# A change to a kernel

A Trainium2 kernel in raw Bass. Each change is traced through the code before it is run; then its result is given, and at the end why.

## The inputs

From the reference program:

~~~python
kernel_name = 'mk_xattn_ffn_d1_seqx_r2_861f9f'
~~~

The reference program's inputs, by name, type and shape:

~~~text
x: float32 [2, 2048, 512]
ctx_1024: float32 [2, 77, 512]
L0_xattn_Wq: float32 [512, 512]
L0_xattn_bq: float32 [512]
L0_xattn_Wk: float32 [512, 512]
L0_xattn_bk: float32 [512]
L0_xattn_Wv: float32 [512, 512]
L0_xattn_bv: float32 [512]
L0_xattn_Wo: float32 [512, 512]
L0_xattn_bo: float32 [512]
L0_ffn_w_gate: float32 [1408, 512]
L0_ffn_w_up: float32 [1408, 512]
L0_ffn_w_down: float32 [512, 1408]
~~~

## The kernel

This version passes the check below. Parts that the changes do not touch are left out, as marked.

~~~python
from collections import namedtuple
from contextlib import ExitStack
import numpy as np
import concourse.bass as bass
from concourse import mybir
F32 = mybir.dt.float32
F32R = mybir.dt.float32r
BF16 = mybir.dt.bfloat16
I16 = mybir.dt.int16
ACT = mybir.ActivationFunctionType
ALU = mybir.AluOpType
AX = mybir.AxisListType
P = 128
B, SEQ, E = 2, 2048, 512
CTX = 77
HEADS, HD = 16, 32
FF = 1408
EC = E // P
FC = FF // P
T = B * SEQ // P
# ... lines 21 to 36 left out
BLK = 16
# ... lines 38 to 42 left out
ULP_SHIFT = 2.0 ** 22
ULP_FLOOR = 1.5 * ULP_SHIFT
RING = 5
GU_N = 352
GU = FF // GU_N
HQ_GROUPS = [(0, 4), (4, 8), (8, FC)]
SC = FC + EC
SB = SC * P // BLK
def valid(t):
    return not isinstance(t, int) or 0 <= t < T
def reached(value):
    return not isinstance(value, int) or value > 0
# ... lines 55 to 60 left out
        self.cols = slice(lo, hi)
        self.blocks = slice(lo and lo // BLK, hi and hi // BLK)
ALL = Part()
class Quant:
    def __init__(self, ctx, nc, name, n):
        nb = n // BLK
        sb = lambda s, shape, dt=F32: ctx.enter_context(nc.sbuf_tensor(f"{name}_{s}", shape, dt))
        sem = lambda s: ctx.enter_context(nc.semaphore(f"{name}_{s}"))
        self.amax, self.scale = sb("amax", [P, nb]), sb("scale", [P, nb])
        self.inv, self.ninv = sb("inv", [P, nb]), sb("ninv", [P, nb])
        self.z, self.magic = sb("z", [P, n]), sb("magic", [P, n], BF16)
        self.amax_ready, self.scale_ready = sem("amax_ready"), sem("scale_ready")
        self.inv_ready, self.ninv_ready = sem("inv_ready"), sem("ninv_ready")
        self.z_ready, self.shifted_ready = sem("z_ready"), sem("shifted_ready")
        self.magic_ready, self.sum_ready, self.grid_ready = sem("magic_ready"), sem("sum_ready"), sem("grid_ready")
    def block_max(self, v, src, part=ALL):
        v.tensor_reduce(self.amax[:, part.blocks], blocks(src[:, part.cols]), AX.X, ALU.max,
                        apply_absolute_value=True).then_inc(self.amax_ready, 1)
    def block_scale(self, v, done, factor=1.0 / QMAX, part=ALL):
        v.wait_ge(self.amax_ready, done)
        v.tensor_scalar(self.scale[:, part.blocks], self.amax[:, part.blocks], factor, TINY,
                        ALU.mult, ALU.max).then_inc(self.scale_ready, 1)
    def invert(self, v, done, part=ALL):
        v.wait_ge(self.scale_ready, done)
        v.reciprocal(self.inv[:, part.blocks], self.scale[:, part.blocks]).then_inc(self.inv_ready, 1)
    def negate(self, v, done, factor=1.0, part=ALL):
        v.wait_ge(self.inv_ready, done)
        v.tensor_scalar(self.ninv[:, part.blocks], self.inv[:, part.blocks], factor, -TIES_DOWN,
                        ALU.mult, ALU.mult).then_inc(self.ninv_ready, 1)
    def divide(self, v, done, src, part=ALL):
        v.wait_ge(self.ninv_ready, done)
        v.tensor_tensor(blocks(self.z[:, part.cols]), blocks(src[:, part.cols]), bcast(self.ninv[:, part.blocks], BLK),
                        ALU.mult).then_inc(self.z_ready, 1)
    def shift(self, s, done, part=ALL):
        s.wait_ge(self.z_ready, done)
        s.activation(self.magic[:, part.cols], self.z[:, part.cols], ACT.Copy, scale=ULP_SHIFT).then_inc(self.shifted_ready, 1)
    def make_magic(self, v, done, part=ALL):
        v.wait_ge(self.shifted_ready, done)
        magic = self.magic[:, part.cols].bitcast(I16)
        v.tensor_scalar(magic, magic, EXP_MASK, HALF_BIT, ALU.bitwise_and, ALU.bitwise_or).then_inc(self.magic_ready, 1)
    def add_magic(self, v, done, part=ALL):
        v.wait_ge(self.magic_ready, done)
        v.scalar_tensor_tensor(out=self.z[:, part.cols], in0=self.magic[:, part.cols], scalar=ULP_FLOOR,
                               in1=self.z[:, part.cols], op0=ALU.max, op1=ALU.add).then_inc(self.sum_ready, 1)
    def take_magic(self, v, done, part=ALL):
        v.wait_ge(self.sum_ready, done)
        v.scalar_tensor_tensor(out=self.z[:, part.cols], in0=self.magic[:, part.cols], scalar=ULP_FLOOR,
                               in1=self.z[:, part.cols], op0=ALU.max, op1=ALU.subtract).then_inc(self.grid_ready, 1)
    def rescale(self, v, done, out, part=ALL):
        v.wait_ge(self.grid_ready, done)
# ... lines 111 to 123 left out
class Setup:
    def __init__(self, nc):
        with ExitStack() as sctx:
            def row(*tiles):
                sctx.enter_context(nc.sbuf_tensor(f"kept_{tiles[0][0]}", [P, KEPT], F32))
                made = [sctx.enter_context(nc.sbuf_tensor(name, shape, F32)) for name, shape in tiles]
                used = sum(int(np.prod(shape[1:])) for _, shape in tiles)
                sctx.enter_context(nc.sbuf_tensor(f"left_{tiles[0][0]}", [P, ROOM - used], F32))
# ... lines 132 to 136 left out
class Shared:
    def __init__(self, ctx, nc):
        sb = lambda name, shape, dt=F32: ctx.enter_context(nc.sbuf_tensor(name, shape, dt))
        self.setup = Setup(nc)
        self.wguh, self.wgul = sb("wguh", [P, EC, 2 * FF], F32R), sb("wgul", [P, EC, 2 * FF], F32R)
# ... lines 142 to 148 left out
        self.quant = Quant(ctx, nc, "quant", E)
        self.xn_ps = ctx.enter_context(nc.psum_tensor("xn_ps", [P, 512], F32))
        self.x1_stored, self.wd_stored = ctx.enter_context(nc.semaphore("x1_stored")), ctx.enter_context(nc.semaphore("wd_stored"))
GU_PIECES = 2 * FC
PIECES = GU_PIECES + FC
class FfnInput:
    def __init__(self, ctx, nc, k):
        sb = lambda name, shape: ctx.enter_context(nc.sbuf_tensor(name, shape, F32))
        sem = lambda name: ctx.enter_context(nc.semaphore(name))
        self.k, self.quant = k, k.quant
# ... lines 159 to 165 left out
        self.xqT_done, self.xqh_ready, self.xql_ready = sem("xqT_done"), sem("xqh_ready"), sem("xql_ready")
# ... lines 167 to 172 left out
    def norm_stats(self, dve, t):
        dve.wait_ge(self.x1_loaded, 16 * (t + 1))
        dve.bn_stats(self.stats[:], self.x1(t)).then_inc(self.stats_ready, 1)
        dve.wait_ge(self.stats_ready, 1)
        dve.wait_ge(self.stats_ready, t + 1)
        dve.bn_aggr(self.mv[:], self.stats[:]).then_inc(self.mv_ready, 1)
    def scalars(self, pool, t):
        pool.wait_ge(self.mv_ready, t + 1)
        pool.tensor_tensor(self.nmean[:], self.mv[:, 0:1], self.k.minus_one[:], ALU.mult).then_inc(self.nmean_ready, 1)
        pool.tensor_tensor(self.veps[:], self.mv[:, 1:2], self.k.eps[:], ALU.add).then_inc(self.veps_ready, 1)
        pool.wait_ge(self.veps_ready, t + 1)
        if reached(t):
            pool.wait_ge(self.quant.ninv_ready, PIECES + t)
        pool.tensor_tensor(self.rstd[:], self.veps[:], self.k.half_neg[:], ALU.pow).then_inc(self.rstd_ready, 1)
        pool.wait_ge(self.rstd_ready, t + 1)
        pool.tensor_tensor(self.rstd_q[:], self.rstd[:], self.k.over_qmax[:], ALU.mult).then_inc(self.rstd_q_ready, 1)
    def centre(self, act, t):
        act.wait_ge(self.nmean_ready, t + 1)
        act.wait_ge(self.x1_loaded, 16 * (t + 1))
        if reached(t):
            act.wait_ge(self.quant.z_ready, PIECES + t)
        act.activation(self.k.xn[:], self.x1(t), ACT.Identity, bias=self.nmean[:, 0:1], scale=1.0).then_inc(self.xc_ready, 1)
    def block_max(self, dve, t):
        dve.wait_ge(self.xc_ready, t + 1)
        self.quant.block_max(dve, self.k.xn[:])
    def invert(self, dve, t):
        dve.wait_ge(self.rstd_q_ready, t + 1)
        self.quant.block_scale(dve, PIECES + t + 1, factor=self.rstd_q[:, 0:1])
        self.quant.invert(dve, PIECES + t + 1)
# ... lines 202 to 207 stand in the diff
        self.quant.rescale(dve, PIECES + t + 1, self.k.w_q[:]).then_inc(self.xq_ready, 1)
    def transpose(self, pe, t):
        pe.wait_ge(self.xq_ready, t + 1)
        if reached(t):
            pe.wait_ge(self.xql_ready, t)
        for c in range(EC):
            last = pe.transpose(self.k.xn_ps[:, c * P:(c + 1) * P], self.k.w_q[:, c * P:(c + 1) * P], self.k.ident[:])
        last.then_inc(self.xqT_done, 1)
    def high(self, act, t):
        act.wait_ge(self.xqT_done, t + 1)
        act.activation(self.k.xnh[:].rearrange("p c k -> p (c k)"), self.k.xn_ps[:], ACT.Copy).then_inc(self.xqh_ready, 1)
    def low(self, dve, t):
        dve.wait_ge(self.xqh_ready, t + 1)
        dve.tensor_tensor(self.k.xnl[:].rearrange("p c k -> p (c k)"), self.k.xn_ps[:],
                          self.k.xnh[:].rearrange("p c k -> p (c k)").bitcast(F32), ALU.subtract).then_inc(self.xql_ready, 1)
Parts = namedtuple("Parts", "sp pool pe act dve")
Over = namedtuple("Over", "q_done q_taken probsT_taken att_ready wo_done x1_ready xb_ready")
def attention(nc, keep, k, f, x, ctx_in, Wq, bq, Wk, bk, Wv, bv, Wo, bo, w_gate, w_up, w_down, x1_dram, wd_dram):
    with ExitStack() as ctx:
        sb = lambda name, shape, dt=F32: ctx.enter_context(nc.sbuf_tensor(name, shape, dt))
        ps = lambda name, shape: ctx.enter_context(nc.psum_tensor(name, shape, F32))
        sem = lambda name: keep.enter_context(nc.semaphore(name))
# ... lines 230 to 240 left out
        xin, xn, xnh, xnl, w_q, wquant, xn_ps = k.xin, k.xn, k.xnh, k.xnl, k.w_q, k.quant, k.xn_ps
# ... lines 242 to 305 left out
        def first_input(a, *tiles):
            return isinstance(a, int) and a - T + 1 in (tiles or (0, 1))
        def sp_part(sp):
# ... lines 309 to 317 left out
            def load_piece(n):
                if n >= 2:
                    sp.wait_ge(wquant.z_ready, n - 1)
# ... lines 321 to 330 left out
            def store_piece(n):
# ... lines 332 to 336 left out
                sp.dma_start(wd_dram[:, :, c, :], wd_out[:, c % 2].bitcast(F32)).then_inc(wd_stored, 16)
# ... lines 338 to 350 left out
            sp.dma_start(bv_all[:], bv.rearrange("(a n) -> a n", a=1).to_broadcast(bv_all.shape)).then_inc(bv_loaded, 16)
            sp.dma_start(bo_all[:], bo.rearrange("(a n) -> a n", a=1).to_broadcast(bo_all.shape)).then_inc(rows_loaded, 16)
# ... lines 353 to 368 left out
            for t in range(T):
                if t + 4 < PIECES:
# ... lines 371 to 376 left out
                if GU_PIECES <= t + 3 < PIECES:
                    store_piece(t + 3)
        def pool_part(pool):
# ... lines 380 to 389 left out
            def divide_piece(n):
                wquant.divide(pool, n + 1, w_in[:, n % 2, :])
# ... lines 392 to 395 left out
            def iteration(a, n, down=None):
# ... lines 397 to 399 left out
                if valid(a + 2):
# ... lines 401 to 426 left out
            row_scale(2)
            divide_piece(2)
            add_bias(1)
# ... lines 430 to 436 stand in the diff
                return max(0, min(n - EC, EC)) + max(0, n - 3 * EC)
            def weight_transposed(i):
                for d in range(EC):
# ... lines 440 to 488 left out
            def transpose_piece(n):
                pe.wait_ge(wq_ready, n + 1)
                if isinstance(n, int):
# ... lines 492 to 496 left out
                for c in range(4):
                    last = pe.transpose(xn_ps[:, c * P:(c + 1) * P], w_q[:, c * P:(c + 1) * P], ident[:])
# ... lines 499 to 515 left out
            def transpose_xn(t):
                pe.wait_ge(xn_ready, t + 1)
                if not isinstance(t, int) or t >= 2:
                    pe.wait_ge(wl_ready, t + 1 if not isinstance(t, int) else min(t + 1, PIECES))
                elif t == 1:
                    pe.wait_ge(wl_ready, 1)
                for c in range(EC):
                    last = pe.transpose(xn_ps[:, c * P:(c + 1) * P], xn[:, c * P:(c + 1) * P], ident[:])
# ... lines 524 to 566 left out
            def iteration(a, n, down=None):
# ... lines 568 to 579 left out
                if isinstance(a, int) and a == T:
                    first_gate(pe, 0)
                if isinstance(a, int) and a == T + 1:
                    first_gate(pe, 1)
                if valid(a - 2):
                    project_out(a - 2)
                if valid(a):
                    scores(a)
                if valid(a - 1):
                    probs_v(a - 1)
                if isinstance(a, int) and a == T:
# ... lines 591 to 593 left out
                if first_input(a, 0):
                    pe.wait_ge(wl_ready, PIECES)
# ... lines 596 to 613 left out
        def act_part(act):
            def att_high(t):
# ... lines 616 to 618 left out
                act.activation(ath[:].rearrange("p c k -> p (c k)"), w_ps[:], ACT.Copy).then_inc(ath_ready, 1)
            def q_copy(t):
# ... lines 621 to 623 left out
                act.activation(q[:], q_ps[:], ACT.Copy).then_inc(q_copied, 1)
            def piece_high(n, down):
                act.wait_ge(wT_done, n + 1)
                if down:
                    c = n - GU_PIECES
                    if isinstance(c, int) and c >= 2:
                        act.wait_ge(wd_stored, 16 * (c - 1))
                    if not isinstance(c, int):
                        act.wait_ge(wd_stored, 16 * (c - 1))
                    dst = wd_out[:, c % 2, 0, :].rearrange("p (c k) -> p c k", k=P)
                else:
                    dst = k.wguh[:, :, bass.ds(n * P, P)]
                act.activation(dst, xn_ps[:].rearrange("p (c k) -> p c k", k=P), ACT.Copy).then_inc(wh_ready, 1)
            def probs_copy(t):
                if reached(t):
                    act.wait_ge(pv_done, 2 * t)
                for bank in range(S_BANKS):
                    n0, n1 = 4 * bank, min(4 * bank + 4, 2 * PV_CHUNKS)
                    act.wait_ge(pT_done, S_BANKS * t + bank + 1)
                    act.activation(probsT[:, n0:n1, :].rearrange("p c k -> p (c k)"), s_ps[:, bank, 0:(n1 - n0) * P],
                                   ACT.Copy).then_inc(pT_ready, 1)
            def xn_high(t):
# ... lines 646 to 648 left out
                act.activation(xnh[:].rearrange("p c k -> p (c k)"), xn_ps[:], ACT.Copy).then_inc(xnh_ready, 1)
            def exps(t):
                if reached(t):
                    act.wait_ge(pT_done, S_BANKS * t)
                for bank in range(S_BANKS):
                    act.wait_ge(nsmax_ready, S_BANKS * t + bank + 1)
                    heads = range(bank * S_HEADS, min((bank + 1) * S_HEADS, HEADS))
                    for h in heads:
                        o = (h % S_HEADS) * CTX
                        last = act.activation(probs[:, h * CTX:(h + 1) * CTX], s_ps[:, bank, o:o + CTX], ACT.Exp,
                                              bias=nsmax[:, h:h + 1], scale=SCALE)
                    last.then_inc(probs_ready, 1)
            def iteration(a, n, down=None):
                down = n >= GU_PIECES if isinstance(n, int) else down
                if first_input(a, 0):
                    act.wait_ge(xnT_done, T)
# ... lines 665 to 670 stand in the diff
                    att_high(a - 2)
                if valid(a - 1):
# ... lines 673 to 679 stand in the diff
                if valid(a):
                    exps(a)
                if piece(n):
                    piece_high(n, down)
                if first_input(a, 0):
                    act.wait_ge(q_done, T)
                    f.high(act, 0)
            def weight_high(i):
                for n in range(i * EC, (i + 1) * EC):
                    act.wait_ge(wt_done, n + 1)
                    act.activation((wkt, wqh, wvt, woh)[i][:, n % EC, :], tp[:, n % TP, :], ACT.Copy).then_inc(wth_ready, 1)
# ... lines 691 to 693 left out
            wquant.shift(act, 1)
# ... lines 695 to 697 left out
            wquant.shift(act, 2)
# ... lines 699 to 702 left out
            wquant.shift(act, 3)
            piece_high(2, False)
            run(act, iteration, 1)
        def dve_part(dve):
            def att_low(t):
# ... lines 708 to 710 left out
                dve.tensor_tensor(atl[:].rearrange("p c k -> p (c k)"), w_ps[:],
                                  ath[:].rearrange("p c k -> p (c k)").bitcast(F32), ALU.subtract).then_inc(atl_ready, 1)
# ... lines 713 to 717 left out
            def xn_low(t):
                dve.wait_ge(xnh_ready, t + 1)
                dve.tensor_tensor(xnl[:].rearrange("p c k -> p (c k)"), xn_ps[:],
                                  xnh[:].rearrange("p c k -> p (c k)").bitcast(F32), ALU.subtract).then_inc(xnl_ready, 1)
# ... lines 722 to 749 left out
            def norm_stats(t):
                dve.wait_ge(x_loaded, 16 * (t + 1))
                dve.bn_stats(stats[:], xin[:, t % RING, :]).then_inc(stats_ready, 1)
                dve.wait_ge(stats_ready, 1)
                dve.wait_ge(stats_ready, t + 1)
                dve.bn_aggr(mv[:], stats[:]).then_inc(mv_ready, 1)
            def norm_apply(t):
# ... lines 757 to 759 left out
                dve.tensor_scalar(xn[:], xin[:, t % RING, :], mv[:, 0:1], rstd[:, 0:1],
                                  ALU.subtract, ALU.mult).then_inc(xn_ready, 1)
            def piece_low(n, down):
                dve.wait_ge(wh_ready, n + 1)
                if down:
                    c = n - GU_PIECES
                    high, low = (wd_out[:, c % 2, i, :].rearrange("p (c k) -> p c k", k=P) for i in range(2))
                else:
                    high, low = (w[:, :, bass.ds(n * P, P)] for w in (k.wguh, k.wgul))
                dve.tensor_tensor(low, xn_ps[:].rearrange("p (c k) -> p c k", k=P), high.bitcast(F32),
                                  ALU.subtract).then_inc(wl_ready, 1)
            def iteration(a, n, down=None):
                down = n >= GU_PIECES if isinstance(n, int) else down
                w = w_in[:, n % 2, :]
                u = a - T + 1
# ... lines 775 to 785 stand in the diff
                    wquant.block_scale(dve, n + 1)
                    wquant.invert(dve, n + 1)
                    wquant.negate(dve, n + 1)
                if valid(a):
                    q_bias(a)
# ... lines 791 to 799 stand in the diff
                    wquant.take_magic(dve, n + 1)
                if first_input(a):
                    wquant.take_magic(dve, PIECES + u + 1)
                if valid(a - 2):
                    residual(a - 2)
                if first_input(a):
                    if u == 0:
                        dve.wait_ge(wT_done, PIECES)
                    f.rescale(dve, u)
                if valid(a):
# ... lines 810 to 816 stand in the diff
                if valid(a + 2):
                    norm_apply(a + 2)
                if piece(n):
                    piece_low(n, down)
                if first_input(a, 0):
                    f.low(dve, 0)
# ... lines 823 to 847 left out
            def weight_low(i):
                hi, lo = ((wqh, wql), (woh, wol))[i // 2]
                for n in range(i * EC, (i + 1) * EC):
                    dve.wait_ge(wth_ready, n + 1)
                    dve.tensor_tensor(lo[:, n % EC, :], tp[:, n % TP, :], hi[:, n % EC, :].bitcast(F32),
                                      ALU.subtract).then_inc(wtl_ready, 1)
            def piece_scales(n):
                dve.wait_ge(piece_loaded, 16 * (n + 1))
                wquant.block_max(dve, w_in[:, n % 2, :])
# ... lines 857 to 859 left out
                wquant.invert(dve, n + 1)
                wquant.negate(dve, n + 1)
            def piece_rounded(n):
                wquant.make_magic(dve, n + 1)
                wquant.add_magic(dve, n + 1)
# ... lines 865 to 867 left out
            norm_stats(0)
# ... lines 869 to 872 left out
            norm_stats(1)
# ... lines 874 to 884 left out
            norm_stats(2)
# ... lines 886 to 893 left out
        over = Over(q_done, q_ready, pT_ready, att_ready, wo_done, x1_ready, xb_ready)
        return Parts(sp_part, pool_part, pe_part, act_part, dve_part), over
def feed_forward(nc, keep, k, f, over, x1_dram, wd_dram, st_dram, out):
    with ExitStack() as ctx:
        sb = lambda name, shape, dt=F32: ctx.enter_context(nc.sbuf_tensor(name, shape, dt))
        sem = lambda name: keep.enter_context(nc.semaphore(name))
# ... lines 900 to 902 left out
        wd = sb("wd", [P, 2, FC, E], F32R)
        hqf = sb("hqf", [P, FC, P])
        hqh, hql = sb("hqh", [P, FC, P], F32R), sb("hql", [P, FC, P], F32R)
        y = sb("y", [P, 2, E])
        hquant = Quant(ctx, nc, "hquant", FF)
        hg = sb("hg", [P, FF], BF16)
        hgt = sb("hgt", [P, FC, P], BF16)
        xgt = sb("xgt", [P, EC, P], BF16)
        xf = k.w_q[:].rearrange("p (c k) -> p c k", k=P)
        scale_cols = sb("scale_cols", [P, SB])
        scale_rows = sb("scale_rows", [SB, P])
        scale_wide = sb("scale_wide", [P, SC, P])
# ... lines 915 to 919 left out
        wd_loaded = sem("wd_loaded")
        xqh, xql, xquant = k.xnh, k.xnl, k.quant
        gate_done, up_done, silu_ready, hid_ready = (sem(n) for n in ("gate_done", "up_done", "silu_ready", "hid_ready"))
# ... lines 923 to 928 stand in the diff
        down_done, y_ready, y_stored = sem("down_done"), sem("y_ready"), sem("y_stored")
        x1_t = x1_dram.rearrange("(t p) d -> t p d", p=P)
        out_t = out.rearrange("b (t p) d -> (b t) p d", p=P)
        NG = len(HQ_GROUPS)
        END = T - 1
        lasth, lastl = (w[:, 0, 0:FF].rearrange("p (c k) -> p c k", k=P) for w in (k.wguh, k.wgul))
        FIRST_PART, LAST_PART = Part(None, 2 * GU_N), Part(2 * GU_N, None)
        def looped(t):
# ... lines 937 to 942 stand in the diff
            return isinstance(t, int) and t == END - 1
        LOOP_FROM, LOOP_TO = 4, T - 2
        MID = HQ_GROUPS[1][1]
        penh, penl = (w[:, 1, 0:FF].rearrange("p (c k) -> p c k", k=P) for w in (k.wguh, k.wgul))
        def high_of(t):
            return lasth if is_end(t) else penh if is_pen(t) else hqh[:]
        def low_of(t):
            return lastl if is_end(t) else penl if is_pen(t) else hql[:]
# ... lines 951 to 959 left out
        def attention_over(eng):
            eng.wait_ge(over.wo_done, T)
            eng.wait_ge(over.x1_ready, T)
            eng.wait_ge(over.xb_ready, T)
            eng.wait_ge(k.wd_stored, 16 * FC)
            eng.wait_ge(k.x1_stored, 16 * T)
        def first_gate(pe, c):
            if c == 0:
                pe.wait_ge(f.xqh_ready, 1)
                pe.wait_ge(f.xql_ready, 1)
# ... lines 970 to 972 left out
            cols = slice(c * GU_N, (c + 1) * GU_N)
            split_matmuls(pe, g_ps[:, c, 0:GU_N], [
                (xqh[:, d, :], xql[:, d, :], k.wguh[:, d, cols], k.wgul[:, d, cols]) for d in range(EC)
            ]).then_inc(gate_done, 1)
        def first_up(pe):
            cols = slice(FF, FF + GU_N)
            split_matmuls(pe, u_ps[:, 0, 0:GU_N], [
                (xqh[:, d, :], xql[:, d, :], k.wguh[:, d, cols], k.wgul[:, d, cols]) for d in range(EC)
            ]).then_inc(up_done, 1)
        def sp_part(sp):
            def store(t):
                sp.wait_ge(y_ready, t + 1)
                if reached(t):
                    sp.wait_ge(y_stored, 16 * t)
# ... lines 987 to 992 stand in the diff
                if reached(t):
                    sp.wait_ge(hqf_ready, t)
                sp.dma_start_transpose(hgt[:], hg[:]).then_inc(hgt_loaded, 16)
# ... lines 996 to 1013 stand in the diff
                    if a - 3 + RING < T:
                        f.load(sp, a - 3 + RING, x1_t[a - 3 + RING])
                if looped(a - 1):
# ... lines 1017 to 1053 stand in the diff
                pe.wait_ge(last_ready, 1 if g == 0 else 2)
                if g < 2:
                    pe.wait_ge(rows_ready, END)
                else:
                    pe.wait_ge(lastl_ready, g - 1)
                c0, c1 = HQ_GROUPS[g]
                for c in range(c0, c1):
                    transposed = pe.transpose(hq_ps[:, g % 2, c - c0, :], hquant.z[:, c * P:(c + 1) * P], ident[:])
                transposed.then_inc(lastT_done, 1)
            def down(t, c0=0, c1=FC):
                if c0 == 0:
                    if is_pen(t) or is_end(t):
                        pe.wait_ge(hid_ready, GU * T)
# ... lines 1067 to 1073 stand in the diff
                        pe.wait_ge(hql_ready, t + 1)
                high, low, total = high_of(t), low_of(t), sum_of(t)
                for g, (first, end) in enumerate(HQ_GROUPS):
                    for c in range(max(first, c0), min(end, c1)):
                        if is_end(t) and c == first:
                            pe.wait_ge(lasth_ready, g + 1)
                            pe.wait_ge(lastl_ready, g + 1)
                        pe.matmul(total, high[:, c, :], wd[:, 0, c, :], start=(c == 0), stop=False)
                        pe.matmul(total, high[:, c, :], wd[:, 1, c, :], start=False, stop=False)
                        summed = pe.matmul(total, low[:, c, :], wd[:, 0, c, :], start=False, stop=(c == FC - 1))
                if c1 == FC:
                    summed.then_inc(down_done, 1)
            def iteration(a):
                if valid(a) and reached(a):
                    gate(a, 0)
                    up(a, 0)
                if looped(a - 1):
                    scales_transposed(a - 1)
                if valid(a):
# ... lines 1093 to 1104 stand in the diff
            run(pe, iteration)
            last_transposed(0)
            down(END - 1, 0, MID)
            last_transposed(1)
            last_transposed(2)
            down(END - 1, MID, FC)
            down(END)
        def act_part(act):
            def silu_of_gate(t, c):
                if not reached(GU * t + c):
                    act.wait_ge(over.q_done, T)
                act.wait_ge(gate_done, GU * t + c + 1)
                if reached(GU * t + c - 1):
                    act.wait_ge(hid_ready, GU * t + c - 1)
# ... lines 1119 to 1134 stand in the diff
                    act.wait_ge(rows_stored, 16 * t)
                act.activation(scale_rows[:], hq_ps[0:SB, 0, 0, :], ACT.Copy).then_inc(rows_ready, 1)
            def hq_high(t):
                act.wait_ge(hqf_ready, t + 1)
                if is_pen(t):
# ... lines 1140 to 1145 stand in the diff
                c0, c1 = HQ_GROUPS[g]
# ... lines 1147 to 1171 stand in the diff
                    hquant.shift(act, T, FIRST_PART)
                if valid(a):
# ... lines 1174 to 1182 stand in the diff
            hquant.shift(act, T + 1, LAST_PART)
            last_high(1)
            last_high(2)
        def dve_part(dve):
            def gate_times_up(t, c):
                if not reached(GU * t + c):
                    dve.wait_ge(over.q_done, T)
                dve.wait_ge(silu_ready, GU * t + c + 1)
                dve.wait_ge(up_done, GU * t + c + 1)
                dve.tensor_tensor(hid[:, c * GU_N:(c + 1) * GU_N], u_ps[:, c % 2, 0:GU_N], silu[:, c % 2, :],
                                  ALU.mult).then_inc(hid_ready, 1)
            def grid(t):
                dve.wait_ge(hquant.sum_ready, t + 1)
                if reached(t):
                    dve.wait_ge(hgt_loaded, 16 * t)
                dve.scalar_tensor_tensor(out=hg[:], in0=hquant.magic[:], scalar=ULP_FLOOR, in1=hquant.z[:],
                                         op0=ALU.max, op1=ALU.subtract).then_inc(hquant.grid_ready, 1)
            def hq_full(t):
                dve.wait_ge(hgt_loaded, 16 * (t + 1))
                dve.wait_ge(wide_loaded, 16 * (P // BLK) * (t + 1))
                dve.tensor_tensor(hqf[:], hgt[:], scale_wide[:, 0:FC, :], ALU.mult).then_inc(hqf_ready, 1)
            def hq_low(t):
                dve.wait_ge(hqh_ready, t + 1)
                dve.tensor_tensor(low_of(t), hqf[:], high_of(t).bitcast(F32), ALU.subtract).then_inc(hql_ready, 1)
            def last_low(g):
                dve.wait_ge(lasth_ready, g + 1)
                c0, c1 = HQ_GROUPS[g]
                dve.tensor_tensor(lastl[:, c0:c1, :], hq_ps[:, g % 2, 0:c1 - c0, :], lasth[:, c0:c1, :].bitcast(F32),
                                  ALU.subtract).then_inc(lastl_ready, 1)
            def divide_last(part, done):
                hquant.block_scale(dve, done, part=part)
                hquant.invert(dve, done, part=part)
                hquant.negate(dve, done, part=part)
                hquant.divide(dve, done, hid[:], part)
            def round_last(part, done):
                hquant.make_magic(dve, done, part)
                hquant.add_magic(dve, done, part)
                hquant.take_magic(dve, done, part)
                hquant.rescale(dve, done, hquant.z[:], part).then_inc(last_ready, 1)
            def add_residual(t):
                dve.wait_ge(down_done, t + 1)
# ... lines 1224 to 1242 stand in the diff
                    if reached(a - 1):
                        dve.wait_ge(cols_ready, a - 1)
                    hquant.block_scale(dve, done)
                    hquant.invert(dve, done)
                    hquant.negate(dve, done)
                    hquant.divide(dve, done, hid[:])
                if looped(a - 2):
# ... lines 1250 to 1282 stand in the diff
                    hquant.block_max(dve, hid[:], FIRST_PART)
                    divide_last(FIRST_PART, T)
                    round_last(FIRST_PART, T)
# ... lines 1286 to 1295 stand in the diff
            hquant.block_max(dve, hid[:], LAST_PART)
            hq_low(END - 1)
            divide_last(LAST_PART, T + 1)
# ... lines 1299 to 1306 left out
def program(nc, x, ctx_in, Wq, bq, Wk, bk, Wv, bv, Wo, bo, w_gate, w_up, w_down, out):
    x1_dram = nc.dram_tensor("x1_dram", (B * SEQ, E), F32, kind="Internal").ap()
    wd_dram = nc.dram_tensor("wd_dram", (P, 2, FC, E), F32, kind="Internal").ap()
    st_dram = nc.dram_tensor("st_dram", (P // BLK, SC * P), F32, kind="Internal").ap()
    with ExitStack() as ctx:
        k = Shared(ctx, nc)
        f = FfnInput(ctx, nc, k)
        att, over = attention(nc, ctx, k, f, x, ctx_in, Wq, bq, Wk, bk, Wv, bv, Wo, bo, w_gate, w_up, w_down, x1_dram,
                              wd_dram)
        ffn, first_gate, first_up = feed_forward(nc, ctx, k, f, over, x1_dram, wd_dram, st_dram, out)
# ... lines 1317 to 1353 left out
~~~

## The check

Each version is built for the chip and then run in the instruction-level simulator with its race detector on. The run must end, and the outputs must be finite and agree with the reference within bounds. A version can fail by a data race, a semaphore race, a deadlock, NaN or inf, wrong values, a read of memory that it has not written, or a refusal by the build. The simulator fills memory that was never written with NaN and refuses most reads of bytes that still belong to an earlier tile.

## Change 1, to the kernel above

~~~diff
--- before.py
+++ after.py
@@ -202,6 +202,10 @@
     def divide(self, dve, t):
         self.quant.negate(dve, PIECES + t + 1, factor=self.rstd[:, 0:1])
         self.quant.divide(dve, PIECES + t + 1, self.k.xn[:])
+    def grid(self, dve, t):
+        dve.wait_ge(self.quant.sum_ready, PIECES + t + 1)
+        dve.scalar_tensor_tensor(out=self.quant.magic[:], in0=self.quant.magic[:], scalar=ULP_FLOOR, in1=self.quant.z[:],
+                                 op0=ALU.max, op1=ALU.subtract).then_inc(self.quant.grid_ready, 1)
     def rescale(self, dve, t):
         if reached(t):
             dve.wait_ge(self.xqT_done, t)
@@ -430,7 +434,7 @@
             add_bias(2)
             rescale_piece(2)
             run(pool, iteration, 1)
-            for t in range(2):
+            for t in range(3):
                 f.scalars(pool, t)
         def pe_part(pe, first_gate, first_up):
             def lows_of(n):
@@ -665,6 +669,8 @@
                     f.centre(act, 0)
                 if first_input(a, 1):
                     f.centre(act, 1)
+                if first_input(a, 2):
+                    f.centre(act, 2)
                 if valid(a):
                     q_copy(a)
                 if valid(a - 2):
@@ -673,7 +679,7 @@
                     probs_copy(a - 1)
                 if piece(n):
                     wquant.shift(act, n + 1)
-                if first_input(a):
+                if first_input(a, 0, 1, 2):
                     wquant.shift(act, PIECES + a - T + 2)
                 if valid(a + 1):
                     xn_high(a + 1)
@@ -775,11 +781,11 @@
                 if piece(n):
                     dve.wait_ge(piece_loaded, 16 * (n + 1))
                     wquant.block_max(dve, w)
-                if first_input(a):
+                if first_input(a, 0, 1, 2):
                     f.block_max(dve, u)
                 if valid(a - 2):
                     att_low(a - 2)
-                if first_input(a):
+                if first_input(a, 0, 1, 2):
                     f.invert(dve, u)
                     f.divide(dve, u)
                 if piece(n):
@@ -791,9 +797,11 @@
                 if piece(n):
                     wquant.make_magic(dve, n + 1)
                     wquant.add_magic(dve, n + 1)
-                if first_input(a):
+                if first_input(a, 0, 1, 2):
                     wquant.make_magic(dve, PIECES + u + 1)
                     wquant.add_magic(dve, PIECES + u + 1)
+                if first_input(a, 2):
+                    f.grid(dve, u)
                 if valid(a + 1):
                     xn_low(a + 1)
                 if piece(n):
@@ -810,7 +818,7 @@
                     score_max(a)
                 if valid(a + 2):
                     norm_stats(a + 2)
-                elif a - T + 2 in (0, 1):
+                elif a - T + 2 in (0, 1, 2):
                     f.norm_stats(dve, a - T + 2)
                 if valid(a - 1):
                     normalise_att(a - 1)
@@ -923,6 +931,7 @@
         cols_ready, rows_done, rows_ready = sem("cols_ready"), sem("rows_done"), sem("rows_ready")
         rows_stored, wide_loaded, hgt_loaded = sem("rows_stored"), sem("wide_loaded"), sem("hgt_loaded")
         xgt_loaded, xf_ready = sem("xgt_loaded"), sem("xf_ready")
+        x_wide_loaded, first_cols_ready = sem("x_wide_loaded"), sem("first_cols_ready")
         hqf_ready, hqh_ready, hql_ready = sem("hqf_ready"), sem("hqh_ready"), sem("hql_ready")
         last_ready, lastT_done, lasth_ready, lastl_ready = (sem(n) for n in (
             "last_ready", "lastT_done", "lasth_ready", "lastl_ready"))
@@ -937,6 +946,14 @@
             return not isinstance(t, int) or 0 <= t < END
         def direct(t):
             return not isinstance(t, int) or 2 <= t < T
+        def rounded(a):
+            if not isinstance(a, int):
+                return a + 2
+            return {0: 3, 1: None}.get(a, a + 2 if a + 2 < T else None)
+        def halves_of(t):
+            if isinstance(t, int) and t == 1:
+                return hqh[:, 0:EC, :], hql[:, 0:EC, :]
+            return xqh, xql
         def is_end(t):
             return isinstance(t, int) and t == END
         def is_pen(t):
@@ -987,6 +1004,9 @@
                 sp.dma_start(out_t[t], y[:, t % 2, :]).then_inc(y_stored, 16)
             def scales_out(t):
                 sp.wait_ge(rows_ready, t + 1)
+                if reached(t):
+                    sp.wait_ge(x_wide_loaded, 16 * (P // BLK) * t)
+                    sp.wait_ge(wide_loaded, 16 * (P // BLK) * t)
                 sp.dma_start(st_dram.rearrange("b (c k) -> (b c) k", k=P), scale_rows[:]).then_inc(rows_stored, 16)
             def grid_transposed(t):
                 sp.wait_ge(hquant.grid_ready, t + 1)
@@ -996,18 +1016,22 @@
             def scales_in(t):
                 sp.wait_ge(rows_stored, 16 * (t + 1))
                 if reached(t):
-                    sp.wait_ge(hqf_ready, t)
                     sp.wait_ge(xf_ready, t)
                 for b in range(P // BLK):
-                    sp.dma_start(scale_wide[b * BLK:(b + 1) * BLK, :, :].rearrange("p c k -> p (c k)"),
-                                 st_dram[b:b + 1, :].to_broadcast([BLK, SC * P])).then_inc(wide_loaded, 16)
+                    sp.dma_start(scale_wide[b * BLK:(b + 1) * BLK, FC:SC, :].rearrange("p c k -> p (c k)"),
+                                 st_dram[b:b + 1, FC * P:SC * P].to_broadcast([BLK, EC * P])).then_inc(x_wide_loaded, 16)
+                if reached(t):
+                    sp.wait_ge(hqf_ready, t)
+                for b in range(P // BLK):
+                    sp.dma_start(scale_wide[b * BLK:(b + 1) * BLK, 0:FC, :].rearrange("p c k -> p (c k)"),
+                                 st_dram[b:b + 1, 0:FC * P].to_broadcast([BLK, FC * P])).then_inc(wide_loaded, 16)
             def x_transposed(t):
                 sp.wait_ge(xquant.grid_ready, PIECES + t + 1)
                 if reached(t - 2):
                     sp.wait_ge(xf_ready, t - 2)
                 sp.dma_start_transpose(xgt[:], xquant.magic[:]).then_inc(xgt_loaded, 16)
             attention_over(sp)
-            sp.dma_start(wd[:].bitcast(F32), wd_dram).then_inc(wd_loaded, 16)
+            sp.dma_start(wd[:, 0].bitcast(F32), wd_dram[:, 0]).then_inc(wd_loaded, 16)
             for a in range(T + 3):
                 if valid(a - 3):
                     store(a - 3)
@@ -1017,37 +1041,42 @@
                     scales_out(a - 1)
                     scales_in(a - 1)
                     grid_transposed(a - 1)
+                if a == 1:
+                    sp.dma_start(wd[:, 1].bitcast(F32), wd_dram[:, 1]).then_inc(wd_loaded, 16)
                 if direct(a + 2):
                     x_transposed(a + 2)
             sp.wait_ge(y_stored, 16 * T)
         def pool_part(pool):
             def iteration(a):
-                if direct(a + 2):
-                    f.scalars(pool, a + 2)
+                if rounded(a) is not None:
+                    f.scalars(pool, rounded(a))
             run(pool, iteration)
         def pe_part(pe):
             def gate(t, c):
                 if c == 0:
                     pe.wait_ge(f.xqh_ready, t + 1)
                     pe.wait_ge(f.xql_ready, t + 1)
+                high, low = halves_of(t)
                 cols = slice(c * GU_N, (c + 1) * GU_N)
                 if reached(GU * t + c - 1):
                     pe.wait_ge(silu_ready, GU * t + c - 1)
                 split_matmuls(pe, g_ps[:, c % 2, 0:GU_N], [
-                    (xqh[:, d, :], xql[:, d, :], k.wguh[:, d, cols], k.wgul[:, d, cols]) for d in range(EC)
+                    (high[:, d, :], low[:, d, :], k.wguh[:, d, cols], k.wgul[:, d, cols]) for d in range(EC)
                 ]).then_inc(gate_done, 1)
             def up(t, c):
+                high, low = halves_of(t)
                 cols = slice(FF + c * GU_N, FF + (c + 1) * GU_N)
                 if reached(GU * t + c - 1):
                     pe.wait_ge(hid_ready, GU * t + c - 1)
                 split_matmuls(pe, u_ps[:, c % 2, 0:GU_N], [
-                    (xqh[:, d, :], xql[:, d, :], k.wguh[:, d, cols], k.wgul[:, d, cols]) for d in range(EC)
+                    (high[:, d, :], low[:, d, :], k.wguh[:, d, cols], k.wgul[:, d, cols]) for d in range(EC)
                 ]).then_inc(up_done, 1)
             def scales_transposed(t):
                 pe.wait_ge(cols_ready, t + 1)
                 if reached(t):
                     pe.wait_ge(rows_ready, t)
                 else:
+                    pe.wait_ge(first_cols_ready, 1)
                     pe.wait_ge(over.att_ready, 2 * T)
                 pe.transpose(hq_ps[0:SB, 0, 0, :], scale_cols[:], ident[:]).then_inc(rows_done, 1)
             def last_transposed(g):
@@ -1067,7 +1096,7 @@
                     elif reached(t):
                         pe.wait_ge(y_ready, t)
                     else:
-                        pe.wait_ge(wd_loaded, 16)
+                        pe.wait_ge(wd_loaded, 16 * 2)
                         pe.wait_ge(over.x1_ready, T)
                     if not is_end(t):
                         pe.wait_ge(hqh_ready, t + 1)
@@ -1093,12 +1122,11 @@
                     if reached(a):
                         gate(a, 1)
                     up(a, 1)
+                    if not reached(a):
+                        f.transpose(pe, 1)
                     gate(a, 2)
                     up(a, 2)
                     gate(a, 3)
-                if not reached(a):
-                    f.transpose(pe, 1)
-                if valid(a):
                     up(a, 3)
                 if valid(a - 2):
                     down(a - 2)
@@ -1119,16 +1147,20 @@
                 act.activation(silu[:, c % 2, :], g_ps[:, c % 2, 0:GU_N], ACT.Silu).then_inc(silu_ready, 1)
             def turn_scales(t):
                 act.wait_ge(hquant.scale_ready, t + 1)
-                if not reached(t):
-                    attention_over(act)
                 if reached(t):
                     act.wait_ge(rows_done, t)
                 turned = scale_cols[:].rearrange("p (b c) -> p b c", c=SC)
                 last = act.activation(turned[:, :, 0:FC], hquant.scale[:].rearrange("p (c b) -> p b c", c=FC), ACT.Copy)
-                if direct(t + 2):
+                if reached(t) and direct(t + 2):
                     act.wait_ge(xquant.scale_ready, PIECES + t + 3)
                     last = act.activation(turned[:, :, FC:SC], xquant.scale[:].rearrange("p (c b) -> p b c", c=EC), ACT.Copy)
                 last.then_inc(cols_ready, 1)
+            def turn_first_scales():
+                attention_over(act)
+                act.wait_ge(xquant.scale_ready, PIECES + 3)
+                turned = scale_cols[:].rearrange("p (b c) -> p b c", c=SC)
+                act.activation(turned[:, :, FC:SC], xquant.scale[:].rearrange("p (c b) -> p b c", c=EC),
+                               ACT.Copy).then_inc(first_cols_ready, 1)
             def scale_rows_out(t):
                 act.wait_ge(rows_done, t + 1)
                 if reached(t):
@@ -1140,6 +1172,8 @@
                     act.wait_ge(up_done, GU * T)
                 elif reached(t):
                     act.wait_ge(down_done, t)
+                else:
+                    act.wait_ge(up_done, GU * 2)
                 act.activation(high_of(t), hqf[:], ACT.Copy).then_inc(hqh_ready, 1)
             def last_high(g):
                 act.wait_ge(lastT_done, g + 1)
@@ -1147,25 +1181,36 @@
                 act.activation(lasth[:, c0:c1, :], hq_ps[:, g % 2, 0:c1 - c0, :], ACT.Copy).then_inc(lasth_ready, 1)
             def x_high(t):
                 act.wait_ge(xf_ready, t - 1)
-                act.wait_ge(up_done, GU * t)
+                act.wait_ge(up_done, GU if isinstance(t, int) and t == 2 else GU * t)
                 act.activation(xqh[:], xf, ACT.Copy).then_inc(f.xqh_ready, 1)
+            def first_high():
+                act.wait_ge(f.xqT_done, 2)
+                act.activation(halves_of(1)[0].rearrange("p c k -> p (c k)"), k.xn_ps[:], ACT.Copy).then_inc(f.xqh_ready, 1)
             def iteration(a):
+                first = isinstance(a, int) and a < 3
+                x = rounded(a)
+                if not reached(a):
+                    turn_first_scales()
                 if looped(a - 1):
                     turn_scales(a - 1)
-                    hquant.shift(act, a)
-                if looped(a - 2):
-                    hq_high(a - 2)
+                    if not first:
+                        hquant.shift(act, a)
                 if valid(a):
                     silu_of_gate(a, 0)
                 if looped(a - 1):
                     scale_rows_out(a - 1)
+                    if first:
+                        hquant.shift(act, a)
+                if looped(a - 2):
+                    hq_high(a - 2)
                 if valid(a):
                     silu_of_gate(a, 1)
-                if direct(a + 2):
-                    f.centre(act, a + 2)
-                    if reached(a):
-                        act.wait_ge(xgt_loaded, 16 * a)
-                    xquant.shift(act, PIECES + a + 3)
+                if not reached(a):
+                    first_high()
+                if x is not None:
+                    f.centre(act, x)
+                    act.wait_ge(xgt_loaded, 16 * (x - 2))
+                    xquant.shift(act, PIECES + x + 1)
                 if valid(a):
                     silu_of_gate(a, 2)
                 if is_end(a):
@@ -1174,9 +1219,6 @@
                     silu_of_gate(a, 3)
                 if direct(a + 1):
                     x_high(a + 1)
-                elif not reached(a):
-                    act.wait_ge(up_done, GU)
-                    f.high(act, 1)
             run(act, iteration)
             hq_high(END - 1)
             last_high(0)
@@ -1224,19 +1266,22 @@
                 if reached(t - 1):
                     dve.wait_ge(y_stored, 16 * (t - 1))
                 dve.tensor_tensor(y[:, t % 2, :], sum_of(t), f.x1(t), ALU.add).then_inc(y_ready, 1)
-            def x_grid(t):
-                dve.wait_ge(xquant.sum_ready, PIECES + t + 1)
-                dve.scalar_tensor_tensor(out=xquant.magic[:], in0=xquant.magic[:], scalar=ULP_FLOOR, in1=xquant.z[:],
-                                         op0=ALU.max, op1=ALU.subtract).then_inc(xquant.grid_ready, 1)
             def x_full(t):
                 dve.wait_ge(xgt_loaded, 16 * (t - 1))
-                dve.wait_ge(wide_loaded, 16 * (P // BLK) * (t - 1))
+                dve.wait_ge(x_wide_loaded, 16 * (P // BLK) * (t - 1))
                 dve.tensor_tensor(xf, xgt[:], scale_wide[:, FC:SC, :], ALU.mult).then_inc(xf_ready, 1)
             def x_low(t):
                 dve.wait_ge(f.xqh_ready, t + 1)
                 dve.tensor_tensor(xql[:], xf, xqh[:].bitcast(F32), ALU.subtract).then_inc(f.xql_ready, 1)
+            def first_low():
+                attention_over(dve)
+                dve.wait_ge(f.xqh_ready, 2)
+                dve.tensor_tensor(halves_of(1)[1].rearrange("p c k -> p (c k)"), k.xn_ps[:],
+                                  halves_of(1)[0].rearrange("p c k -> p (c k)").bitcast(F32),
+                                  ALU.subtract).then_inc(f.xql_ready, 1)
             def iteration(a):
-                h, x = looped(a - 1), direct(a + 2)
+                h, x = looped(a - 1), rounded(a)
+                second = isinstance(a, int) and a == 1
                 done = a
                 if h:
                     hquant.block_max(dve, hid[:])
@@ -1250,33 +1295,43 @@
                     hq_full(a - 2)
                 if valid(a - 3):
                     add_residual(a - 3)
+                if second:
+                    dve.wait_ge(hquant.z_ready, done)
+                    gate_times_up(a, 0)
                 if h:
                     hquant.make_magic(dve, done)
                     hquant.add_magic(dve, done)
+                if valid(a) and not second:
+                    gate_times_up(a, 0)
+                if h:
                     grid(a - 1)
-                if valid(a):
-                    gate_times_up(a, 0)
-                if x:
-                    f.norm_stats(dve, a + 2)
+                if x is not None:
+                    f.norm_stats(dve, x)
                 if valid(a):
                     gate_times_up(a, 1)
-                if x:
-                    f.block_max(dve, a + 2)
+                if not reached(a):
+                    first_low()
+                if x is not None:
+                    f.block_max(dve, x)
                     if reached(a):
                         dve.wait_ge(cols_ready, a)
-                    f.invert(dve, a + 2)
-                    f.divide(dve, a + 2)
+                    else:
+                        dve.wait_ge(first_cols_ready, 1)
+                    f.invert(dve, x)
+                    f.divide(dve, x)
                 if looped(a - 2):
                     hq_low(a - 2)
                 if valid(a):
                     gate_times_up(a, 2)
-                if x:
-                    xquant.make_magic(dve, PIECES + a + 3)
-                    xquant.add_magic(dve, PIECES + a + 3)
+                if x is not None:
+                    xquant.make_magic(dve, PIECES + x + 1)
+                    xquant.add_magic(dve, PIECES + x + 1)
                 if direct(a + 1):
                     x_full(a + 1)
-                if x:
-                    x_grid(a + 2)
+                if x is not None:
+                    f.grid(dve, x)
+                if second:
+                    x_low(a + 1)
                 if is_end(a):
                     dve.wait_ge(hid_ready, GU * a + 2)
                     dve.wait_ge(cols_ready, END)
@@ -1286,10 +1341,8 @@
                     hq_full(END - 1)
                 if valid(a):
                     gate_times_up(a, 3)
-                if direct(a + 1):
+                if direct(a + 1) and not second:
                     x_low(a + 1)
-                elif not reached(a):
-                    f.low(dve, 1)
                 if valid(a):
                     dve.wait_ge(hid_ready, GU * (a + 1))
             run(dve, iteration)
~~~

### Trace

1. Hunks in order.
- FfnInput gains `grid`: in-place on quant.magic, reads quant.z, sum_ready to grid_ready.
- Attention Pool: `range(3)` scalars. Act: `centre(act, 2)` and shift for tile 2. DVE: block_max, invert, divide, magic, grid and norm_stats for tile 2.
- Semaphores x_wide_loaded and first_cols_ready; helpers `rounded`, `halves_of`.
- SP: scales_out gets two waits, scales_in splits into FC:SC and 0:FC, wd loads in two halves.
- Pool follows `rounded`. PE: gate/up of tile 1 read hqh/hql; transpose(1) moves before gate(0,2); wd_loaded wait is 32.
- Act: turn_first_scales, first_high, hq_high(0) waits up_done 8, x_high(2) waits up_done 4, reordering.
- DVE: first_low, reordering of gate_times_up(a,0), x_low(2) earlier.

2. Tile counts. Tile 2 is rounded in attention; `rounded` gives a=0→3, a=1→None, a=2→4, a=3→5, ..., a=29→31, then None. Every tile 2..31 appears once, in order. Quant counters are PIECES+x+1 throughout: shift(PIECES+4) at a=0 matches divide(3).

3. Attention tail, a=T. DVE runs u=1, then norm_stats(2) by `a - T + 2 in (0, 1, 2)`. Could bn_aggr overwrite mv while Pool reads it? invert(1) already waited rstd_q_ready 2. Could Pool overwrite nmean under centre(1)? scalars(2) needs mv_ready 3, issued after block_max(1) waited xc_ready 2. rstd is held by `wait_ge(self.quant.ninv_ready, PIECES + t)` with t=2, which negate(1) meets.

4. a=T+1. Act centre(2) waits nmean_ready 3 and z_ready PIECES+2, so xn is free. DVE: block_max(2) needs xc_ready 3, then att_low, invert, divide to z_ready PIECES+3. Act `wquant.shift(act, PIECES + a - T + 2)` is PIECES+3. magic's earlier reader take_magic(1) was waited by rescale(1) through grid_ready before divide(2). `f.grid` waits sum_ready PIECES+3. No cycle: Act issues att_high(T-1) before the shift. The load of x1 tile 2 is in left-out SP lines; the feed-forward SP part first loads tile 5, so tiles 0 to 4 come from there. Its exact waits are not visible.

5. a=0, Act: turn_first_scales waits attention_over and scale_ready PIECES+3, writes scale_cols FC:SC from tile 2's scale. DVE waits `first_cols_ready, 1` before invert(3) replaces that scale. attention_over asks only for attention-side counts, so it needs no feed-forward instruction.

6. Does transpose(1) have its inputs and a free xn_ps? It waits xq_ready 2 and xql_ready 1, so f.low(0) has read the bank. first_high waits xqT_done 2; PE reaches it after up(0,1), which has no hid wait. first_high writes hqh, memory reused from attention: the same Act queue passed attention_over. first_low has its own attention_over and xqh_ready 2, and the halves are [P,512] against xn_ps's [P,512]. VectorE takes one PSUM input here, as the Trainium skill's PSUM page allows. w_q's next writer is x_full(2), after first_low, so after xqT_done 2.

7. a=0 continued. Act centre(3), then xgt_loaded 16*(3-2)=16, which SP's x_transposed(2) supplies from grid_ready PIECES+3. Only then does shift overwrite magic. DVE's divide(3) precedes gate_times_up(0,2), and Act's shift precedes silu(0,2): both advance. x_transposed(3) waits xf_ready 1 before replacing xgt.

8. a=1. PE gate(1,0): xqh_ready 2, xql_ready 2, silu_ready 3; up: hid_ready 3. scales_transposed(0): cols_ready 1 and first_cols_ready 1, covering both column ranges of scale_cols. DVE divides hid, waits z_ready 1, then writes hid by gate_times_up(1,0); that needs silu 5, which Act runs before the shift. Act scale_rows_out(0) waits rows_done 1, available after up(1,0). Then shift(1), and make_magic proceeds.

9. x_low(2) before gate_times_up(1,3): can Act reach x_high(2)? silu(1,3) needs gate_done 8 and hid_ready 6; DVE has given 7. gate(1,3) needs silu_ready 6 and x_high needs xf_ready 1 from x_full(2), which precedes x_low. x_full waits x_wide_loaded 128: SP scales_in(0) after rows_stored 16. No cycle. x_high's up_done 4 is enough for xqh, since tile 1 is read from hqh; xql is covered through xqh_ready 3.

10. a=2. hq_high(0) overwrites hqh: hqf_ready 1 and `up_done, GU * 2` = 8, after every matmul of tile 1. The skill's TensorE page says matmuls complete in order, so gate(1,3) is done also. hq_low(0) waits hqh_ready 1, carrying the same order to hql. hq_high stands before silu(2,1), but hq_full(0) is earlier on DVE than gate_times_up(2,0), so it is met. Act's shift(2) waits rows_done 2, behind up(2,0) with hid_ready 7.

11. Scales. turn_scales(1) waits scale_ready PIECES+4, tile 3's; DVE waits cols_ready 2 before invert(4). In general turn_scales(a-1) takes tile a+1. The last is t=29, scale_ready PIECES+32, tile 31. t=30 sends an old but written FC:SC.

12. DMA counters. Each generation is 8 DMAs, 128. scales_out(t) waits 128*t on both semaphores, so neither generation overlaps the next, and st_dram is not overwritten under a read. This matters since the DMA page warns that two DMAs in flight can fill one count early. The x half waits xf_ready t (x_full(t+1)), the other hqf_ready t. scales_in(30) needs xf_ready 30, supplied by x_full(31). xgt_loaded steps one transpose at a time. Both transposes issue from SP, one stream.

13. wd halves: the second is issued at SP a=1, after attention_over, and down(0) at PE a=2 waits 32, the full sum of both. No wait at 16 remains among the shown lines.

14. Middle trip, a=10: Act turn_scales(9), shift(10), silu(10,0), rows, hq_high(8) on hqf_ready 9 and down_done 8. DVE: divide, hq_full(8), add_residual(7), magic, gate_times_up(10,0), grid(9), tile 12. x_high(11) waits up_done 44 and xf_ready 10. PE's up(10,0) needs hid_ready 39, from trip 9. Closed.

15. End. a=30: x None, direct(31) still runs x_full(31) with x_wide_loaded 3840 from scales_in(29), then x_high(31) and x_low(31). a=31: grid(30) follows gate_times_up(31,0) but precedes divide_last on z. The final part keeps its waits.

16. No fault was found. SBUF does not grow; two semaphores are added, their total not countable from the shown lines. The riskiest new access is first_high/first_low using hqh and hql for tile 1, closed by attention_over at the front and `act.wait_ge(up_done, GU * 2)` at the back. The residue is the left-out x1 loads for tile 2. The forecast is a pass.

Verdict before the run: it passes the check (chance of passing: 85 in 100).

### Result

The version passed the check. It also gave the right result on a Trainium2 chip.

## Why change 1 passed

A near version failed with a data race:

~~~text
RaceCondition: Single-core race (core 0)
WRITE(st_dram) without proper synchronization with prior op READ(st_dram) that updates wide_loaded to 16, but this WRITE only waited on wide_loaded >= 0. Both are SDMA packets (numbered per (queue, engine) ring, over the whole run, in the order their producers registered them): prior is packets on HWDGE queue of SP (qSPDynamicHW) engines 0,1,2,3,4,5,6,7,8,9,10,11,12,13,14,15 (#158 on engine 0); current is packets on HWDGE queue of SP (qSPDynamicHW) engines 0,1,2,3,4,5,6,7,8,9,10,11,12,13,14 (#169 on engine 0): the two DMAs spray these bytes over their engines differently (or the simulator does [cut]
[cut]
~~~

From that version to this one:

~~~diff
--- before.py
+++ after.py
@@ -1005,4 +1005,7 @@
             def scales_out(t):
                 sp.wait_ge(rows_ready, t + 1)
+                if reached(t):
+                    sp.wait_ge(x_wide_loaded, 16 * (P // BLK) * t)
+                    sp.wait_ge(wide_loaded, 16 * (P // BLK) * t)
                 sp.dma_start(st_dram.rearrange("b (c k) -> (b c) k", k=P), scale_rows[:]).then_inc(rows_stored, 16)
             def grid_transposed(t):
~~~

The most fragile place is `st_dram`, one buffer that `scales_out(t)` rewrites every trip while the broadcasts of `scales_in(t-1)` may still read it. `scales_out` and `scales_in` share SP's queue, but the Trainium skill's DMA page says placement on one queue does not order two DMAs; only a wait on the full semaphore count does.

Before the change, one `wide_loaded` count covered all of `scale_wide`. `x_full(t+1)` waited for it in DVE trip t, before the `block_scale` of trip t+1 that leads through `cols_ready`, `rows_done` and `rows_ready` to `scales_out(t)`. Now `x_full` waits only on `x_wide_loaded`, and `hq_full(t-1)` waits on `wide_loaded` after that `block_scale`. The read of the 0:FC columns therefore needs its own edge: `sp.wait_ge(wide_loaded, 16 * (P // BLK) * t)`.

The near version lacks it. Its message names a write of `st_dram` against a read that raises `wide_loaded` to 16, with only `wide_loaded >= 0` waited for; likely `scales_out(1)` against the first 0:FC broadcast of `scales_in(0)`. At t=1 the added wait asks for 128, all eight broadcasts. The companion `x_wide_loaded` wait repeats an order that `x_full` already gives.

The trace in hindsight. The forecast was right. Step 12 decided the risk that the near version fell to: it counted 8 DMAs, 128 per generation, and quoted the waits on both semaphores as what keeps `st_dram` from being overwritten under a read. It did not say that moving `x_full` to `x_wide_loaded` removed the old protection, and step 16 ranked the `hqh`/`hql` reuse above it. Steps 4 and 16 rested on left-out loads of x1, and step 16 on an uncounted semaphore total; the passing run settles both for the check, and the correct chip run agrees.

To carry over. When one DMA completion semaphore is split in two, find every earlier buffer reuse that the old wait ordered indirectly, here the rewrite of the DRAM staging buffer. Check that each half's full count is waited for before that rewrite, since sharing a queue does not order the DMAs when the two spray these bytes over their engines differently.
